# A change to a kernel

A Trainium2 kernel in Tile for eight cores. Each change is traced through the code before it is run; then its result is given, and at the end why.

## The inputs

From the reference program:

~~~python
kernel_name = 'mk_macaron_d1_jaxref_r8_b66e17'
~~~

The reference program's inputs, by name, type and shape, before any split over the cores:

~~~text
L0_attn_x: bfloat16 [4, 512, 128]
L0_attn_ln1_g: bfloat16 [128]
L0_attn_ln1_b: bfloat16 [128]
L0_attn_wq: bfloat16 [128, 128]
L0_attn_wk: bfloat16 [128, 128]
L0_attn_wv: bfloat16 [128, 128]
L0_attn_wo: bfloat16 [128, 128]
L0_attn_ln2_g: bfloat16 [128]
L0_attn_ln2_b: bfloat16 [128]
L0_attn_w1: bfloat16 [128, 512]
L0_attn_w2: bfloat16 [512, 128]
L0_ffn_router_W: bfloat16 [128, 8]
L0_ffn_router_b: bfloat16 [8]
L0_ffn_W1: bfloat16 [8, 128, 512]
L0_ffn_b1: bfloat16 [8, 512]
L0_ffn_W2: bfloat16 [8, 512, 128]
L0_ffn_b2: bfloat16 [8, 128]
~~~

## The kernel

This version passes the check below.

~~~python
from concourse import mybir, bass
from concourse.libnrt import PhysicalAddress, logical_to_physical_core_id, get_dma_mask_from_physical
BF = mybir.dt.bfloat16
F32 = mybir.dt.float32
U32 = mybir.dt.uint32
I8 = mybir.dt.int8
ALU = mybir.AluOpType
ACT = mybir.ActivationFunctionType
AX = mybir.AxisListType
POOL = mybir.EngineType.Pool
D, E, FF, H, T = 128, 8, 512, 16, 128
EPS = 1e-5
EPS2 = EPS * EPS / (1.0 + EPS)
STT = ["f00", "f01", "a0", "a1", "b0", "b1", "f10", "f11"]
LN2 = 0.6931471805599453
PE = mybir.EngineType.PE
CONF = {"00": "AADADADD", "01": "AADADADD", "10": "AADADADD", "11": "AADADADD"}
DSET = {q: frozenset(e for e in range(8) if c[e] == "D") for q, c in CONF.items()}
DSETS = sorted({tuple(sorted(d)) for d in DSET.values() if d})
BSET = {e for c in CONF.values() for e in range(8) if c[e] == "B"}
ORDER = """
mx00 rd1 stf10 eq0 Yz103 Yz105 hz0040 ones iota rch1 qiu11 z002 pq1 z110 yg0110 accb10 mva0 rsa1 z106 u11 pk1 pq0
acc0000 z004 mvf10 u01 hz1152 yg1110 x2a1 aT0 accb01 yg0100 g00 yg0112 kvr0 hz1012 mou01 out1 mvf11 z003 ex10'
gaTu11 aw1g ix11 Yz017 mvb1 hz1040 hz0100 sm10 rsf10 b1pad7 hz0032 xT00 stf11 hz0030 mou11 kvp0 Yz003 rsf01
pb2e24672 hz1102 lnT0 hz1100 Ta0 hz1150 pr10 Yz006 mva1 pqT1 ix10 cen gc1 acc1110 moa0 gb00 yg0002 rsf00 mx01 gT01
Yz117 wkvq lp01 stb0 vqP1 acc1100 hz0002 buP ident32 hz1000 yg1112 yg1010 hz1020 mou10 nrmf01 gau00 hz0152 nd0 mvb0
yg1000 rsa0 accb00 lg00 z101 hz0112 Tb1 z007 hz0160 wkvqP x2T0 accb11 pr00 qiu00 yg0010 Yz102 nrmf10 kP0 kvs1 Yz112
sm11 pr11 pb2e2467 pr01 ix01 Tf11 ix00 Yz000 x20 x21 gc0 To1 Yz001 acc0012 Yz111 rsh0 qiu01 at0 acc0002 x1h0 nb1
x1T1 kvp1 oh10 Yz104 GTu11 z116 Yz007 ex11 z010 Yz016 To0 hz1120 b1t yg0012 Ta1 x1h1 mou00 gaTu10 hz1160 Tf10 ex11'
z014 bkvqP mob0 mask nm00 rd0 gau01 b1pad2 Yz106 nde0 sm00 u00 stb1 Yz002 x3s_1 z016 z012 Tq1 kvs0 Tb0 gau10 hz1030
g01 lg11 z000 ve1 z113 ek0 x1_1 nrmh0 qiu10 gaTu00 acc0010 z111 kvr1 aT1 gb01 q1 z005 Yz011 hz1110 gau11 yg1100
Yz115 out0 xT01 hz0120 acc1112 z006 x2h0 nrmf11 Yz004 hz1130 b1pad6 hz0110 hz1132 eq1 k1 gT11 at1 yo1 pk0 z013 rsb0
GTu01 GTu10 nrmh1 mx10 hz1060 hz1112 acc1010 Yz116 sta0 pb2e24676 kP1 Yz113 gp11 ve0 x1T0 Yz005 acc1002 yg1102
hz0050 bb0 acc1012 pqT0 hz1032 x1hf1 nrmf00 b2e2467 hz1052 sta1 stf00 yo0 x1s0 acc1102 nm01 pb2e24677 k0 x1_0 x2T1
hz0020 nde1 hz0000 hz0070 x2a0 hz0170 GTu00 lp00 mx11 z104 pb2e24674 bb1 dl11 z112 oh01 mvf01 ex10 bkvq hz1050 vqP0
x3s_0 lp11 x1s1 Yz100 Tq0 acc0110 yg0000 z114 gp01 lnpT oh11 gelu gp00 gT00 hz0150 u10 Yz110 Yz114 Tf00 z015
acc0112 mob1 x1hf0 Yz107 gp10 x2h1 Yz012 hz1140 hz0052 lg10 z100 hz0012 Yz013 hz0140 rsh1 yg1002 m0 hz1002 lp10
yg1012 xT11 b1tp acc1000 Yz101 z102 aw1gP mvf00 yg0102 z107 hz0010 gaTu01 nd1 lg01 xT10 stf01 z017 oh00 hm moa1
hz1170 z001 dl10 acc0100 z011 sm01 z103 hz0132 z105 Tf01 Yz015 gT10 q0 z117 ek1 bu10 rsf11 rsb1 Yz014 rch0 acc0102
b1pad4 hz0102 hz0060 Yz010 hz1010 hz1070 hz0130 z115
"""
HOLD = False
def input_shard_spec():
    return {"L0_attn_x": ("core_a", ("core_b", "hbm"), None)}
def _phys(arm, rank):
    lg = arm.logical - arm.logical % 8 + rank
    return logical_to_physical_core_id(lg, arm.node_id_4, trn_type="TRN2")
def _transfer(src, dst, core, mask, sem):
    pa = PhysicalAddress.from_phys(core)
    return bass.RemoteDMATransfer(
        dma_engine_mask=mask, srcs=[src],
        dsts=[bass.Dst(dst, rid=pa.rid, pnc=pa.pnc, write_sem=sem.sem)])
def send_group(cc, arm, src, dst, ranks, sem, per):
    ps = _phys(arm, arm.logical % 8)
    taken, out = 0, []
    for r in ranks:
        pd = _phys(arm, r)
        free = get_dma_mask_from_physical(ps, pd) & ~taken
        mine = [e for e in range(16) if free >> e & 1][:per]
        assert len(mine) == per
        m = sum(1 << e for e in mine)
        taken |= m
        out.append(_transfer(src, dst, pd, m, sem))
    cc.remote_dma_fused(out)
def send_home(cc, arm, halves, sem):
    r = arm.logical % 8
    if r == 0:
        return
    ps, pd = _phys(arm, r), _phys(arm, 0)
    legal = [e for e in range(16) if get_dma_mask_from_physical(ps, pd) >> e & 1]
    home = [1 << legal[(2 * r + k) % len(legal)] for k in (0, 1)]
    cc.remote_dma_fused([_transfer(src, dst, pd, m, sem) for (src, dst), m in zip(halves, home)] +
                        [_transfer(*halves[0], ps, 0xFFFF & ~sum(home), sem)])
PE_NS = 0.52
def pe(n, cols):
    return n * max(cols * PE_NS, 26)
def dve(n, src="p", acc=1.0):
    return ((62 if src == "p" else 66) + n / acc) / 0.96
def act(n, src="p", ptr=0):
    return ((61 if src == "p" else 112) + n) / 1.2 + 93 * ptr
LAT = {("D", "D"): 127, ("D", "P"): 175, ("D", "G"): 155, ("D", "A"): 150,
       ("P", "D"): 196, ("P", "A"): 196, ("P", "G"): 196, ("P", "P"): 0,
       ("A", "A"): 130, ("A", "D"): 152, ("A", "P"): 190, ("A", "G"): 150,
       ("G", "D"): 70, ("G", "A"): 70, ("G", "P"): 100, ("G", "G"): 100}
class Op:
    def __init__(self, alts, deps, alloc, uses, bonus):
        self.alts, self.deps, self.alloc, self.uses, self.bonus = alts, deps, alloc, uses, bonus
        self.outs, self.extra, self.after, self.shared = [], 0, 0, False
        self.eng = self.fn = self.start = self.end = None
class Sched:
    CAP = {"z": 4, "s": 4, "y": 2, "m": 2, "a": 3}
    LONG, LONG_CAP = "yma", 6
    def __init__(self, n):
        self.free = [(0.0, b) for b in range(n)]
        self.held = dict.fromkeys(self.CAP, 0)
        self.ops, self.made, self.bonus, self.names = [], {}, 0, {}
        self.bank_of, self.users, self.cls, self.last = {}, {}, {}, {}
    def at(self, token, ns):
        self.made[token] = ns
    def alias(self, token, *others):
        all_ = []
        for t in (token, *others):
            m = self.made.get(t, [])
            all_ += m if isinstance(m, list) else [m]
        self.made[token] = all_
    def op(self, alts, rd=(), wr=(), alloc=None, cls=None, uses=(), extra=0):
        deps = []
        for t in rd:
            m = self.made[t]
            deps += m if isinstance(m, list) else [m]
        o = Op(alts, [d for d in deps if isinstance(d, Op)], alloc, list(uses), self.bonus)
        o.after = max([d for d in deps if not isinstance(d, Op)], default=0)
        o.extra = extra
        for d in o.deps:
            d.outs.append(o)
        for t in wr:
            self.made[t] = o
        if alloc:
            self.cls[alloc] = cls
            o.uses.append(alloc)
        for u in o.uses:
            self.users.setdefault(u, []).append(o)
        n = self.names[wr[0]] = self.names.get(wr[0], 0) + 1
        o.name = wr[0] + "'" * (n - 1)
        self.ops.append(o)
        return o
    def ranks(self):
        for o in reversed(self.ops):
            own = min(a[1] for a in o.alts) + o.extra
            o.path = own + max([d.path + 160 for d in o.outs], default=0)
            o.bonus = max([o.bonus] + [d.bonus for d in o.outs if not d.shared])
            o.base = -(o.path + o.bonus)
    def run(self, order="", hold=False):
        self.ranks()
        place = {m: i for i, m in enumerate(order.split())}
        for o in self.ops:
            o.rank = place.get(o.name, o.base)
        clock = {"P": 4150.0, "D": 2000.0, "A": 2300.0, "G": 2700.0}
        left = list(self.ops)
        wants = [o for o in left if o.alloc]
        t = 0.0
        def ready(o, e):
            r = o.after
            for d in o.deps:
                if d.end is None:
                    return None
                r = max(r, d.end + d.extra + LAT[d.eng, e])
            for u in o.uses:
                eng, end = self.last.get(u, (e, 0))
                if eng != e:
                    r = max(r, end + LAT[eng, e])
            if o.alloc:
                c = self.cls[o.alloc]
                if not self.free or self.held[c] >= self.CAP[c] or (
                        c in self.LONG and sum(self.held[k] for k in self.LONG) >= self.LONG_CAP):
                    return None
                r = max(r, min(self.free)[0])
                if len(self.free) == 1 and any(w.rank < o.rank and all(d.end is not None for d in w.deps)
                                               for w in wants):
                    return None
            return r
        while left:
            nxt = []
            for e in "PDAG":
                if clock[e] > t + 1e-6:
                    nxt.append(clock[e])
                    continue
                best, soon = None, []
                for o in left:
                    mine = [a for a in o.alts if a[0] == e]
                    if not mine:
                        continue
                    r = ready(o, e)
                    if r is None:
                        continue
                    if r > t + 1e-6:
                        nxt.append(r)
                        if len(o.alts) == 1:
                            soon.append((r, o.rank))
                        continue
                    if len(o.alts) > 1 and any(
                            a[0] != e and max(clock[a[0]], ready(o, a[0])) + a[1] < t + mine[0][1] - 1 for a in o.alts):
                        nxt.append(t + 20)
                        continue
                    if best is None or o.rank < best[0].rank:
                        best = (o, mine[0])
                if best and not (hold and any(w < best[0].rank and r < t + 0.6 * best[1][1] for r, w in soon)):
                    o, a = best
                    o.eng, o.fn, o.start, o.end = e, a[2], t, t + a[1]
                    clock[e] = o.end
                    left.remove(o)
                    nxt.append(o.end)
                    if o.alloc:
                        b = min(self.free)
                        self.free.remove(b)
                        self.held[self.cls[o.alloc]] += 1
                        self.bank_of[o.alloc] = b[1]
                        wants.remove(o)
                    for u in o.uses:
                        self.last[u] = (e, o.end)
                        if all(x.end is not None for x in self.users[u]):
                            self.held[self.cls[u]] -= 1
                            self.free.append((max(x.end for x in self.users[u]) + 150, self.bank_of[u]))
            later = [n for n in nxt if n > t + 1e-6]
            if left:
                assert later, [o.uses for o in left][:10]
                t = min(later)
        self.ops.sort(key=lambda o: o.start)
        return self.ops
    def keep_warm(self, fn, first, gap=330, ns=270):
        held = []
        for name, b in self.bank_of.items():
            us = self.users[name]
            held.append((b, min(u.start for u in us) - 50, max(u.end for u in us) + 150))
        pes = [o for o in self.ops if o.eng == "P"]
        new, t = [], first
        for o in pes + [None]:
            if o is None:
                break
            while t > 0 and o.start - t >= gap:
                ok = [b for b in range(8) if not any(h[0] == b and h[1] < t + ns and h[2] > t for h in held)]
                if ok:
                    d = Op([], [], None, [], 0)
                    d.eng, d.start, d.end, d.fn = "P", t, t + ns, (lambda b=ok[-1]: fn(b))
                    new.append(d)
                t += ns
            t = max(t, o.end)
        self.ops = sorted(self.ops + new, key=lambda o: o.start)
        return self.ops
def kernel(tc, ins, outs):
    nc = tc.nc
    x, out = ins["L0_attn_x"], outs[0]
    I = {k[3:]: v for k, v in ins.items()}
    V, A, G, P = nc.vector, nc.scalar, nc.gpsimd, nc.tensor
    with (
        tc.sbuf_pool(name="const", bufs=1) as cp,
        tc.psum_pool(name="ps", bufs=1) as pp,
    ):
        banks = [pp.tile([128, 512], F32, name=f"bank{i}") for i in range(8)]
        S = Sched(8)
        def sb(name, shape, dt=F32):
            return cp.tile(shape, dt, name=name)
        def bank(name, dt=F32):
            b = banks[S.bank_of[name]][:]
            return b if dt == F32 else b.bitcast(dt)
        xb = sb("xb", [T, 2, D], BF)
        w1 = sb("w1", [D, E, FF], BF)
        w2 = sb("w2", [128, E, 4, D], BF)
        b1n = sb("b1n", [128, FF], BF)
        rw = sb("rw", [D, E], BF)
        rb = sb("rb", [T, E], BF)
        b2n = sb("b2n", [128, D], BF)
        V.memset(b1n[:].bitcast(F32), 0.0)
        V.memset(b2n[:].bitcast(F32), 0.0)
        wqkv = sb("wqkv", [D, 3, D], BF)
        lnp = sb("lnp", [4, D], BF)
        wo = sb("wo", [D, D], BF)
        aw1 = sb("aw1", [D, FF], BF)
        aw2 = sb("aw2", [128, 4, D], BF)
        tiny = sb("tiny", [128, 1])
        G.memset(tiny[:], 0.0)
        stt = sb("stt", [T, 8, 9])
        w1d = I["ffn_W1"].rearrange("e d f -> d e f")
        w2d = I["ffn_W2"].rearrange("e (p c) d -> p e c d", c=4)
        for k, e in enumerate((nc.sync, A)):
            e.dma_start(out=xb[64 * k:64 * k + 64], in_=x.rearrange("b (a s) d -> s a b d", s=2)[k])
        A.activation(tiny[:], tiny[:], ACT.Exp)
        A.dma_start(out=rw[:], in_=I["ffn_router_W"][:, :])
        A.dma_start(out=b1n[:E], in_=I["ffn_b1"][:, :])
        for k in range(0, E, 2):
            nc.sync.dma_start(out=w1[:, k:k + 2, :], in_=w1d[:, k:k + 2, :])
            if k == 0:
                A.dma_start(out=rb[:], in_=I["ffn_router_b"][None, :].broadcast_to([T, E]))
                A.dma_start(out=b2n[:E], in_=I["ffn_b2"][:, :])
            nc.sync.dma_start(out=w2[:, k:k + 2], in_=w2d[:, k:k + 2])
        for i, n in enumerate(("wk", "wv", "wq")):
            nc.sync.dma_start(out=wqkv[:, i, :], in_=I["attn_" + n][:, :])
        for i, n in enumerate(("ln1_g", "ln1_b", "ln2_g", "ln2_b")):
            nc.sync.dma_start(out=lnp[i:i + 1, :], in_=I["attn_" + n][None, :])
        nc.sync.dma_start(out=wo[:], in_=I["attn_wo"][:, :])
        nc.sync.dma_start(out=aw1[:], in_=I["attn_w1"][:, :])
        nc.sync.dma_start(out=aw2[:], in_=I["attn_w2"].rearrange("(c p) d -> p c d", p=128))
        S.at("x", 2460)
        for k in range(4):
            S.at(f"w1{k}", 3500 + 1600 * k)
            S.at(f"w2{k}", 4300 + 1600 * k)
        for n, ns in (("b1n", 3600), ("rw", 2600), ("rb", 4300), ("b2n", 5100), ("wqkv", 9700), ("lnp", 10300),
                      ("wo", 11200), ("aw1", 11800), ("aw2", 12200)):
            S.at(n, ns)
        ident = sb("ident", [128, 128], BF)
        nhalf = sb("nhalf", [128, 1])
        neg1 = sb("neg1", [128, 1])
        ee = sb("ee", [128, E])
        one = sb("one", [128, 3, 128], BF)
        oneb = sb("oneb", [128, 128], BF)
        junk = sb("junk", [128, 512], BF)
        iota8 = sb("iota8", [T, E], U32)
        b1t = sb("b1t", [128, E, 4])
        nb1 = sb("nb1", [128, E, 4], BF)
        b1pad = {e: sb(f"b1pad{e}", [128, 4, 128], BF) for d in DSETS for e in d}
        sel = sb("sel", [128, E, T], BF)
        hm = sb("hm", [128, H])
        mask = sb("mask", [128, D + H])
        ident32 = sb("ident32", [128, 128])
        cen = sb("cen", [128, 128], BF)
        gc = [sb(f"gc{i}", [128, 128], BF) for i in range(2)]
        bb = [sb(f"bb{i}", [128, 128], BF) for i in range(2)]
        wkvq = sb("wkvq", [D, 3, D], BF)
        bkvq = sb("bkvq", [T, 3, D])
        aw1g = sb("aw1g", [D, FF], BF)
        bu10 = sb("bu10", [T, FF])
        eps_row = sb("eps_row", [128, D + H])
        one32 = sb("one32", [128, 128])
        b2e = {d: sb("b2e" + "".join(map(str, d)), [128, D], BF) for d in DSETS}
        ohs = {f"{w}{t}": sb(f"oh{w}{t}", [T, 128], BF) for w in range(2) for t in range(2)}
        gbs = [sb(f"gb{t}", [T, 128], BF) for t in range(2)]
        lnT = sb("lnT", [128, 4])
        kvs = [sb(f"kvs{t}", [128, D + H], BF) for t in range(2)]
        kvr = [sb(f"kvr{t}", [128, 4, D + H], BF) for t in range(2)]
        yo = [sb(f"yo{t}", [T, D], BF) for t in range(2)]
        og = [sb(f"og{t}", [T, 4, 2, D], BF) for t in range(2)]
        ve = [sb(f"ve{t}", [T, D + H], BF) for t in range(2)]
        with tc.manual_schedule():
            V.memset(junk[:].bitcast(F32), 0.0)
            G.memset(stt[:], 0.0)
            G.memset(stt[:, :, 8:9], D * EPS)
            G.memset(stt[:, 2:4, 8:9], D * EPS2)
            for t in range(2):
                V.memset(og[t][:].rearrange("p a b c -> p (a b c)").bitcast(F32), 0.0)
            for o in (*gbs, *ohs.values()):
                V.memset(o[:].bitcast(F32), 0.0)
            V.memset(nhalf[:], -0.5)
            V.memset(neg1[:], -1.0)
            V.memset(ee[:], 2.718281828459045)
            G.memset(ident[:], 0.0)
            G.affine_select(out=ident[:], in_=ident[:], compare_op=ALU.not_equal, fill=1.0,
                            base=0, pattern=[[-1, 128]], channel_multiplier=1)
            for _ in range(8):
                P.matmul(banks[7][:], lhsT=junk[:, 0:128], rhs=junk[:], start=True, stop=True)
        seen = {}
        def passes(key, total, ap, pairs):
            for l, r in pairs:
                n = seen[key] = seen.get(key, 0) + 1
                P.matmul(ap, lhsT=l, rhs=r, start=n == 1, stop=n == total)
        def pe_op(n, cols, fn, **k):
            return S.op([("P", pe(n, cols), fn)], **k)
        def ve_op(ns, fn, **k):
            return S.op([("D", ns, fn)], **k)
        def copy_op(o, name, n, dt=F32, p=128, scale=None, **k):
            src = lambda: bank(name, dt)[:p, :n]
            return S.op([("D", dve(n), lambda: V.tensor_copy(out=o, in_=src())),
                         ("A", act(n), lambda: A.copy(o, src()))], uses=[name], **k)
        def relu_op(o, name, n, **k):
            src = lambda: bank(name)[:, :n]
            return S.op([("D", dve(n), lambda: V.tensor_scalar(out=o, in0=src(), scalar1=0.0, scalar2=None, op0=ALU.max)),
                         ("A", act(n), lambda: A.activation(o, src(), ACT.Relu))], uses=[name], **k)
        def stats(key, src, tok, uses=()):
            st, mv = stt[:, STT.index(key), :], sb("mv" + key, [T, 2])
            ve_op(202, lambda: V.bn_stats(out=st[:, :6], in_=src()), rd=[tok], wr=["st" + key], uses=uses)
            ve_op(75, lambda: V.bn_aggr(out=mv[:], in_=st), rd=["st" + key], wr=["mv" + key])
            return mv
        def rstd(key, mv, mvtok, more=None):
            r = sb("rs" + key, [T, 1])
            c = mv[:, 1:2]
            if more:
                c = sb("rc" + key, [T, 1])[:]
                ve_op(69, lambda: V.tensor_scalar(out=c, in0=mv[:, 1:2], scalar1=more, scalar2=None, op0=ALU.add),
                      rd=[mvtok], wr=["rc" + key])
            S.op([("G", 505, lambda: G.tensor_tensor(out=r[:], in0=c, in1=nhalf[:], op=ALU.pow))],
                 rd=["rc" + key if more else mvtok], wr=["rs" + key])
            return r
        def norm(key, src, tok, mv, mvtok, r, rtok, dt, pool=False, uses=()):
            o = sb("nrm" + key, [T, D], dt)
            f = lambda eng: lambda: eng.tensor_scalar(out=o[:], in0=src(), scalar1=mv[:, 0:1], scalar2=r[:],
                                                      op0=ALU.subtract, op1=ALU.mult)
            alts = [("D", 256, f(V))] + ([("G", 763, f(G))] if pool else [])
            S.op(alts, rd=[tok, mvtok, rtok], wr=["nrm" + key], uses=uses)
            return o
        def transposed(key, src, tok):
            pe_op(1, 128, lambda: P.transpose(out=bank("T" + key, BF)[:, :128], in_=src[:], identity=ident[:]),
                  rd=[tok], wr=["T" + key], alloc="T" + key, cls="s")
        def gains(i, later):
            S.op([("D", 110, lambda: V.tensor_scalar(out=gc[i][:], in0=cen[:], scalar1=lnT[:, 2 * i:2 * i + 1],
                                                     scalar2=10.0 if i else (1.0 + EPS) ** -0.5,
                                                     op0=ALU.mult, op1=ALU.mult))], rd=["cen", "lnT0"] + later, wr=[f"gc{i}"])
            S.op([("G", 250, lambda: G.tensor_copy(out=bb[i][:], in_=lnT[:, 2 * i + 1:2 * i + 2].broadcast_to([128, 128])))],
                 rd=["lnT0"] + later, wr=[f"bb{i}"])
        def mlp_weights():
            gains(1, ["kvs0"])
            pe_op(1, 512, lambda: P.matmul(bank("aw1g")[:], lhsT=gc[1][:], rhs=aw1[:], start=True, stop=True),
                  rd=["gc1", "aw1"], wr=["aw1gP"], alloc="aw1g", cls="s")
            copy_op(aw1g[:], "aw1g", 512, rd=["aw1gP"], wr=["aw1g"])
            pe_op(1, 512, lambda: P.matmul(bank("bu")[:], lhsT=bb[1][:], rhs=aw1[:], start=True, stop=True),
                  rd=["bb1", "aw1"], wr=["buP"], alloc="bu", cls="s")
            S.op([("D", dve(512), lambda: V.tensor_scalar(out=bu10[:], in0=bank("bu"), scalar1=10.0, scalar2=None, op0=ALU.mult)),
                  ("A", act(512), lambda: A.activation(bu10[:], bank("bu"), ACT.Copy, scale=10.0))],
                 rd=["buP"], wr=["bu10"], uses=["bu"])
        def consts():
            S.bonus = 0
            def b1_t():
                for c in range(4):
                    P.transpose(out=bank("b1t", BF)[:, c * E:(c + 1) * E], in_=b1n[:E, c::4], identity=ident[:E, :E])
            pe_op(4, 32, b1_t, rd=["b1n"], wr=["b1tp"], alloc="b1t", cls="s")
            ve_op(98, lambda: V.tensor_copy(out=b1t[:].rearrange("p e c -> p c e"),
                                            in_=bank("b1t", BF)[:, :32].rearrange("p (c e) -> p c e", e=E)),
                  rd=["b1tp"], wr=["b1t"], uses=["b1t"])
            ve_op(85, lambda: V.tensor_scalar(out=nb1[:], in0=b1t[:], scalar1=-1.0, scalar2=None, op0=ALU.mult),
                  rd=["b1t"], wr=["nb1"])
            for e in b1pad:
                def pad(e=e):
                    G.memset(b1pad[e][:].rearrange("p b c -> p (b c)").bitcast(F32), 0.0)
                    G.tensor_copy(out=b1pad[e][:, :, e], in_=b1t[:, e, :])
                S.op([("G", 350, pad)], rd=["b1t"], wr=[f"b1pad{e}"])
            if BSET:
                S.op([("D", 1100, lambda: V.tensor_copy(out=sel[:], in_=ident[:, :E].unsqueeze(2).broadcast_to([128, E, T])))],
                     wr=["sel"])
            def late_ones():
                for tile_, v in ((oneb[:], 1.0), (one[:, 0, :], 1.0 / 128), (one[:, 1, :], 0.0), (one[:, 2, :], 1.0 / 128),
                                 (one32[:], 1.0), (eps_row[:, 0:D], 0.0), (eps_row[:, D:], 1e-6 / 128)):
                    G.memset(tile_, v)
            S.op([("G", 900, late_ones)], rd=["rsf01"], wr=["ones"])
            S.op([("G", 80, lambda: G.iota(iota8[:], pattern=[[1, E]], base=0, channel_multiplier=0))],
                 rd=["rsf01"], wr=["iota"])
            def head_mask():
                G.memset(hm[:], 1.0)
                G.affine_select(out=hm[:], in_=hm[:], compare_op=ALU.is_ge, fill=0.0,
                                base=0, pattern=[[-8, H]], channel_multiplier=1)
                G.affine_select(out=hm[:], in_=hm[:], compare_op=ALU.is_ge, fill=0.0,
                                base=7, pattern=[[8, H]], channel_multiplier=-1)
                for t in range(2):
                    G.memset(ve[t][:, D:], 1.0)
            S.op([("G", 750, head_mask)], rd=["rsf01"], wr=["hm"])
            S.op([("G", 260, lambda: G.tensor_copy(out=mask[:, 0:D].rearrange("p (h e) -> p h e", e=8),
                                                   in_=hm[:].unsqueeze(2).broadcast_to([128, H, 8])))], rd=["hm"], wr=["m0"])
            S.op([("G", 110, lambda: G.tensor_copy(out=mask[:, D:], in_=hm[:]))], rd=["m0"], wr=["mask"])
            pe_op(1, 128, lambda: P.transpose(out=bank("lnp", BF)[:, :4], in_=lnp[:], identity=ident[:4, :4]),
                  rd=["lnp"], wr=["lnpT"], alloc="lnp", cls="s")
            ve_op(69, lambda: V.tensor_copy(out=lnT[:], in_=bank("lnp", BF)[:, :4]), rd=["lnpT"], wr=["lnT0"], uses=["lnp"])
            S.op([("G", 250, lambda: G.tensor_copy(out=ident32[:], in_=ident[:]))], rd=["rsf01"], wr=["ident32"])
            S.op([("D", 102, lambda: V.tensor_scalar(out=cen[:], in0=ident[:], scalar1=-1.0 / D, scalar2=None,
                                                     op0=ALU.add))], rd=["nb1"], wr=["cen"])
            gains(0, [])
            flat = lambda t: t[:].rearrange("p a b -> p (a b)")
            def b_kvq():
                P.matmul(bank("bkvq")[:, :384], lhsT=oneb[:], rhs=flat(one), start=True, stop=False)
                P.matmul(bank("bkvq")[:, :384], lhsT=bb[0][:], rhs=flat(wqkv), start=False, stop=True)
            pe_op(1, 384, lambda: P.matmul(bank("wkvq")[:, :384], lhsT=gc[0][:], rhs=flat(wqkv), start=True, stop=True),
                  rd=["gc0", "wqkv"], wr=["wkvqP"], alloc="wkvq", cls="s")
            copy_op(flat(wkvq), "wkvq", 384, rd=["wkvqP"], wr=["wkvq"])
            pe_op(2, 384, b_kvq, rd=["bb0", "wqkv", "ones"], wr=["bkvqP"], alloc="bkvq", cls="s")
            copy_op(flat(bkvq), "bkvq", 384, rd=["bkvqP"], wr=["bkvq"])
        def ffn_in(t, src, tok, w, uses=()):
            q = f"{w}{t}"
            mv = stats("f" + q, src, tok, uses)
            r = rstd("f" + q, mv, "mvf" + q)
            xn = norm("f" + q, src, tok, mv, "mvf" + q, r, "rsf" + q, BF, uses=uses)
            transposed("f" + q, xn, "nrmf" + q)
            xT = sb("xT" + q, [D, T], BF)
            copy_op(xT[:], "Tf" + q, 128, BF, rd=["Tf" + q], wr=["xT" + q])
            return xT, xn
        def ffn(t, src, tok, w, otile, otok, xT, xn):
            q = f"{w}{t}"
            conf, masked = CONF[q], [e for e in range(E) if CONF[q][e] == "M"]
            lg, mx = sb("lg" + q, [T, E]), sb("mx" + q, [T, 8])
            ix, oh = sb("ix" + q, [T, 8], U32), ohs[q]
            ex, sm, pr, nm = sb("ex" + q, [T, E]), sb("sm" + q, [T, 1]), sb("pr" + q, [T, 1]), sb("nm" + q, [T, 1])
            gT = sb("gT" + q, [128, T], BF)
            pe_op(1, 8, lambda: P.matmul(bank("lp" + q)[:, :E], lhsT=xT[:], rhs=rw[:], start=True, stop=True),
                  rd=["xT" + q, "rw"], wr=["lp" + q], alloc="lp" + q, cls="s")
            ve_op(77, lambda: V.tensor_tensor(out=lg[:], in0=bank("lp" + q)[:, :E], in1=rb[:], op=ALU.add),
                  rd=["lp" + q, "rb"], wr=["lg" + q], uses=["lp" + q])
            ve_op(77, lambda: V.max(out=mx[:], in_=lg[:]), rd=["lg" + q], wr=["mx" + q])
            ve_op(77, lambda: V.max_index(out=ix[:], in_max=mx[:], in_values=lg[:]), rd=["mx" + q, "lg" + q], wr=["ix" + q])
            ve_op(77, lambda: V.tensor_tensor(out=oh[:, :E], in0=iota8[:], in1=ix[:, 0:1].broadcast_to([T, E]),
                                              op=ALU.is_equal), rd=["ix" + q, "iota"], wr=["oh" + q])
            oh32 = sb("ohf" + q, [T, E])
            if masked:
                ve_op(77, lambda: V.tensor_tensor(out=oh32[:], in0=iota8[:], in1=ix[:, 0:1].broadcast_to([T, E]),
                                                  op=ALU.is_equal), rd=["ix" + q, "iota"], wr=["ohf" + q])
            if w == 0:
                S.op([("G", 151, lambda: G.tensor_scalar(out=nm[:], in0=mx[:, 0:1], scalar1=-1.0, scalar2=LN2,
                                                         op0=ALU.mult, op1=ALU.add))], rd=["mx" + q], wr=["nm" + q])
                S.op([("A", 286, lambda: A.activation(ex[:], lg[:], ACT.Exp, bias=nm[:], accum_out=sm[:]))],
                     rd=["nm" + q, "lg" + q], wr=["sm" + q])
            else:
                dl = sb("dl" + q, [T, E])
                S.op([("G", 200, lambda: G.tensor_scalar(out=dl[:], in0=lg[:], scalar1=mx[:, 0:1], scalar2=LN2,
                                                         op0=ALU.subtract, op1=ALU.add))], rd=["mx" + q, "lg" + q], wr=["dl" + q])
                for i in (0, 4):
                    S.op([("G", 980, lambda i=i: G.tensor_tensor(out=ex[:, i:i + 4], in0=ee[:, i:i + 4],
                                                                 in1=dl[:, i:i + 4], op=ALU.pow))],
                         rd=["dl" + q] + (["ex" + q] if i else []), wr=["ex" + q])
                ve_op(75, lambda: V.reduce_sum(out=sm[:], in_=ex[:], axis=AX.X), rd=["ex" + q], wr=["sm" + q])
            ve_op(75, lambda: V.reciprocal(out=pr[:], in_=sm[:]), rd=["sm" + q], wr=["pr" + q])
            g, gtok, gb = oh, "oh" + q, oh
            if w == 0:
                g, gb, gtok = sb("g" + q, [T, E]), gbs[t], "g" + q
                ve_op(73, lambda: V.tensor_scalar(out=g[:], in0=oh[:, :E], scalar1=pr[:], scalar2=None, op0=ALU.mult),
                      rd=["oh" + q, "pr" + q], wr=["g" + q])
                S.op([("G", 150, lambda: G.tensor_copy(out=gb[:, :E], in_=g[:]))], rd=["g" + q], wr=["gb" + q])
            pe_op(1, 128, lambda: P.transpose(out=bank("gp" + q, BF)[:, :T], in_=gb[:], identity=ident[:]),
                  rd=["gb" + q if w == 0 else gtok], wr=["gp" + q], alloc="gp" + q, cls="s")
            copy_op(gT[:], "gp" + q, T, BF, rd=["gp" + q], wr=["gT" + q])
            ohT, ohtok = gT, "gT" + q
            if w == 0 and masked:
                ohT, ohtok = sb("ohT" + q, [128, T], BF), "ohT" + q
                transposed("oh" + q, oh, "oh" + q)
                copy_op(ohT[:], "Toh" + q, T, BF, rd=["Toh" + q], wr=["ohT" + q])
            hm_ = sb("hM" + q, [128, 4, T], BF)
            if masked:
                xm = sb("xm" + q, [D, E, T], BF)
                for j in masked[::2]:
                    xk, X = sb(f"xk{q}{j}", [T, 2, D], BF), f"xk{q}{j}"
                    def mask_x(j=j, xk=xk):
                        for i in range(2):
                            V.tensor_scalar(out=xk[:, i, :], in0=xn[:], scalar1=oh32[:, j + i:j + i + 1], scalar2=None,
                                            op0=ALU.mult)
                    ve_op(220, mask_x, rd=["nrmf" + q, "ohf" + q], wr=[X])
                    def t_x(xk=xk, X=X):
                        for i in range(2):
                            P.transpose(out=bank(X, BF)[:, i * T:(i + 1) * T], in_=xk[:, i, :], identity=ident[:])
                    pe_op(2, 128, t_x, rd=[X], wr=["T" + X], alloc=X, cls="s")
                    copy_op(xm[:, j:j + 2, :].rearrange("p a b -> p (a b)"), X, 2 * T, BF, rd=["T" + X], wr=["m" + X])
                for i in range(2):
                    Z = f"zM{q}{i}"
                    def l1m(Z=Z, i=i):
                        for c in range(2):
                            a = bank(Z)[:, c * T:(c + 1) * T]
                            for e in masked:
                                P.matmul(a, lhsT=w1[:, e, 2 * i + c::4], rhs=xm[:, e, :], start=e == masked[0], stop=False)
                            P.matmul(a, lhsT=b1n[:, 2 * i + c::4], rhs=ohT[:], start=False, stop=True)
                    pe_op(2 * len(masked) + 2, 128, l1m, rd=[f"mxk{q}{j}" for j in masked[::2]] + [ohtok, "b1n"] +
                          [f"w1{e // 2}" for e in masked], wr=[Z], alloc=Z, cls="z")
                    relu_op(hm_[:, 2 * i:2 * i + 2, :].rearrange("p a b -> p (a b)"), Z, 2 * T, rd=[Z], wr=["h" + Z])
            for half in range(2):
                ytok = []
                Y = f"y{q}{half}"
                for i in range(2) if half * 4 in masked else ():
                    ytok.append(f"YM{q}{half}{i}")
                    def l2m(i=i, Y=Y, half=half):
                        for c in (2 * i, 2 * i + 1):
                            P.matmul(bank(Y), lhsT=hm_[:, c, :], rhs=w2[:, 4 * half:4 * half + 4, c, :], start=c == 0, stop=c == 3)
                    pe_op(2, 512, l2m, rd=[f"hzM{q}{i}", f"w2{2 * half}", f"w2{2 * half + 1}"] + ([ytok[0]] if i else []),
                          wr=[ytok[-1]], **(dict(uses=[Y]) if i else dict(alloc=Y, cls="y")))
                for k in range(4) if half * 4 not in masked else ():
                    e = half * 4 + k
                    Z = f"z{q}{e}"
                    h = sb(f"h{q}{e}", [128, 4, T], BF)
                    B = conf[e] == "B"
                    def l1(Z=Z, e=e, B=B):
                        for c in range(4):
                            a = bank(Z)[:, c * T:(c + 1) * T]
                            P.matmul(a, lhsT=w1[:, e, c::4], rhs=xT[:], start=True, stop=not B)
                            if B:
                                P.matmul(a, lhsT=b1n[:, c::4], rhs=sel[:, e, :], start=False, stop=True)
                    pe_op(8 if B else 4, 128, l1, rd=["xT" + q, f"w1{e // 2}"] + (["b1n", "sel"] if B else []), wr=[Z],
                          alloc=Z, cls="z")
                    parts = [f"h{Z}0"]
                    if conf[e] == "D":
                        ve_op(dve(4 * T), lambda Z=Z, h=h, e=e: V.tensor_tensor(
                            out=h[:], in0=bank(Z).rearrange("p (c t) -> p c t", t=T),
                            in1=nb1[:, e, :].unsqueeze(2).broadcast_to([128, 4, T]), op=ALU.max),
                            rd=[Z, "nb1"], wr=[f"h{Z}0"], uses=[Z])
                    elif B:
                        relu_op(h[:].rearrange("p a b -> p (a b)"), Z, 4 * T, rd=[Z], wr=[f"h{Z}0"])
                    else:
                        for c0 in (0, 2):
                            def relu(Z=Z, h=h, c0=c0, e=e):
                                for c in (c0, c0 + 1):
                                    A.activation(h[:, c, :], bank(Z)[:, c * T:(c + 1) * T], ACT.Relu, bias=b1t[:, e, c:c + 1])
                            S.op([("A", 2 * act(T, "p", 1), relu)], rd=[Z, "b1t"], wr=[f"h{Z}{c0}"], uses=[Z])
                        parts.append(f"h{Z}2")
                    ytok.append(f"Y{Z}")
                    def l2(h=h, e=e, k=k, Y=Y):
                        for c in range(4):
                            P.matmul(bank(Y)[:, k * D:(k + 1) * D], lhsT=h[:, c, :], rhs=w2[:, e, c, :],
                                     start=c == 0, stop=c == 3)
                    pe_op(4, 128, l2, rd=parts + [f"w2{e // 2}"] + ([ytok[0]] if k else []), wr=[f"Y{Z}"],
                          **(dict(alloc=Y, cls="y") if k == 0 else dict(uses=[Y])))
                for j in (0, 2):
                    yg = sb(f"yg{q}{half}{j}", [T, 2, D], BF)
                    def gate_v(yg=yg, Y=Y, j=j, half=half):
                        V.tensor_tensor(out=yg[:], in0=bank(Y)[:, j * D:(j + 2) * D].rearrange("p (k d) -> p k d", d=D),
                                        in1=g[:, half * 4 + j:half * 4 + j + 2].unsqueeze(2).broadcast_to([T, 2, D]),
                                        op=ALU.mult)
                    S.op([("D", dve(2 * D), gate_v)], rd=ytok + [gtok], wr=[f"yg{q}{half}{j}"], uses=[Y])
                    pe_op(2, 128, lambda yg=yg: passes("acc" + q, 10 - w, bank("acc" + q)[:, :D], [
                        (ident[:], yg[:, i, :]) for i in range(2)]), rd=[f"yg{q}{half}{j}"] + ([f"acc{q}00"] if half + j else []),
                        wr=[f"acc{q}{half}{j}"],
                        **(dict(alloc="acc" + q, cls="a") if half + j == 0 else dict(uses=["acc" + q])))
            b2s, b2tok = b2n, "b2n"
            if DSET[q]:
                d = tuple(sorted(DSET[q]))
                b2s, b2tok = b2e[d], "b2e" + "".join(map(str, d))
                if b2tok not in S.made:
                    B = "p" + b2tok
                    pe_op(1, 128, lambda: passes(B, 4 * len(d) + 1, bank(B)[:, :D], [(ident[:], b2n[:])]),
                          rd=["b2n"], wr=[B], alloc=B, cls="a")
                    for e in d:
                        pe_op(4, 128, lambda e=e: passes(B, 4 * len(d) + 1, bank(B)[:, :D], [
                            (b1pad[e][:, c, :], w2[:, e, c, :]) for c in range(4)]),
                            rd=[B, f"b1pad{e}", f"w2{e // 2}"], wr=[f"{B}{e}"], uses=[B])
                    copy_op(b2s[:], B, D, rd=[f"{B}{e}" for e in d], wr=[b2tok])
            pe_op(1, 128, lambda: passes("acc" + q, 10 - w, bank("acc" + q)[:, :D], [(gT[:], b2s[:])]),
                  rd=["gT" + q, b2tok, f"acc{q}00"], wr=[f"accb{q}"], uses=["acc" + q])
            done = [f"acc{q}{h}{j}" for h in (0, 1) for j in (0, 2)] + [f"accb{q}"]
            if w == 0:
                o = pe_op(1, 128, lambda: passes("acc" + q, 10, bank("acc" + q)[:, :D], [(ident[:], xb[:, t, :])]),
                          rd=[f"acc{q}00"], wr=[otok], uses=["acc" + q])
                for n in done:
                    S.alias(otok, n)
            else:
                ve_op(263, lambda: V.scalar_tensor_tensor(out=otile[:], in0=bank("acc" + q)[:, :D], scalar=pr[:],
                                                          in1=src, op0=ALU.mult, op1=ALU.add),
                      rd=done + ["pr" + q, tok], wr=[otok], uses=["acc" + q])
        def attention(t):
            q, X = f"{t}", f"acc0{t}"
            tok = f"x1_{t}"
            src = lambda: bank(X)[:, :D]
            x1h, x1T, x1 = sb("x1h" + q, [T, D], BF), sb("x1T" + q, [D, T], BF), sb("x1" + q, [T, D])
            copy_op(x1h[:], X, D, rd=[tok], wr=["x1h" + q])
            mv = stats("a" + q, src, tok, [X])
            copy_op(x1[:], X, D, rd=[tok, "st" + "a" + q], wr=["x1s" + q])
            transposed("a" + q, x1h, "x1h" + q)
            copy_op(x1T[:], "Ta" + q, 128, BF, rd=["Ta" + q], wr=["x1T" + q])
            r2 = rstd("a" + q, mv, "mva" + q)
            pe_op(1, 128, lambda: P.matmul(bank("k" + q)[:, :D], lhsT=x1T[:], rhs=wkvq[:, 0, :], start=True, stop=True),
                  rd=["x1T" + q, "wkvq"], wr=["kP" + q], alloc="k" + q, cls="z")
            pe_op(1, 256, lambda: P.matmul(bank("vq" + q)[:, :2 * D], lhsT=x1T[:],
                                           rhs=wkvq[:, 1:3, :].rearrange("p a b -> p (a b)"), start=True, stop=True),
                  rd=["x1T" + q, "wkvq"], wr=["vqP" + q], alloc="vq" + q, cls="z")
            def scaled(nm, o, src_bank, at, i):
                ve_op(230, lambda: V.scalar_tensor_tensor(out=o, in0=bank(src_bank)[:, at:at + D], scalar=r2[:],
                                                          in1=bkvq[:, i, :], op0=ALU.mult, op1=ALU.add),
                      rd=["kP" + q if i == 0 else "vqP" + q, "rsa" + q, "bkvq"], wr=[nm + q], uses=[src_bank])
            def phi(nm, k1):
                ex, o = sb(f"e{nm}{q}", [T, D]), sb(f"p{nm}{q}", [T, D], BF)
                S.op([("A", act(128, "s", 1), lambda: A.activation(ex[:], k1[:], ACT.Exp, bias=neg1[:]))],
                     rd=[nm + q], wr=[f"e{nm}{q}"])
                ve_op(202, lambda: V.scalar_tensor_tensor(out=o[:], in0=ex[:], scalar=1.0, in1=k1[:],
                                                          op0=ALU.min, op1=ALU.max),
                      rd=[f"e{nm}{q}", nm + q], wr=[f"p{nm}{q}"])
                return o
            k1, q1 = sb("k1" + q, [T, D]), sb("q1" + q, [T, D])
            scaled("k", k1[:], "k" + q, 0, 0)
            scaled("ve", ve[t][:, :D], "vq" + q, 0, 1)
            scaled("q", q1[:], "vq" + q, D, 2)
            pk = phi("k", k1)
            pe_op(1, 144, lambda: P.matmul(bank("kvp" + q)[:, :D + H], lhsT=pk[:], rhs=ve[t][:], start=True, stop=True),
                  rd=["pk" + q, "ve" + q], wr=["kvp" + q], alloc="kvp" + q, cls="s")
            ve_op(219, lambda: V.tensor_tensor(out=kvs[t][:], in0=bank("kvp" + q)[:, :D + H], in1=mask[:], op=ALU.mult),
                  rd=["kvp" + q, "mask"], wr=["kvs" + q], uses=["kvp" + q])
            S.op([("G", 300, lambda: exchange(t))], rd=["kvs" + q], wr=["kvr" + q], extra=1700)
            pq_, pq = phi("q", q1), sb("pqT" + q, [D, T], BF)
            transposed("q" + q, pq_, "pq" + q)
            copy_op(pq[:], "Tq" + q, 128, BF, rd=["Tq" + q], wr=["pqT" + q])
            r1 = rstd("h" + q, mv, "mva" + q, EPS - EPS2)
            hf = norm("h" + q, lambda: x1[:], "x1s" + q, mv, "mva" + q, r1, "rsh" + q, F32, pool=True)
            x1hf = sb("x1hf" + q, [T, D])
            S.op([("G", 409, lambda: G.tensor_tensor(out=x1hf[:], in0=x1[:], in1=hf[:], op=ALU.add))],
                 rd=["x1s" + q, "nrmh" + q], wr=["x1hf" + q])
            if t == 1:
                S.op([("A", 1450, lambda: A.activation(tiny[:], tiny[:], ACT.Gelu_apprx_tanh))],
                     rd=["eq0", "eq1", "ek0", "ek1", "sm00", "sm01"], wr=["gelu"]).shared = True
            return hf, x1hf, pq
        def attention_out(t, hf, x1hf, pq, x3):
            q = f"{t}"
            pe_op(4, 144, lambda: P.matmul(bank("nd" + q)[:, :D + H], lhsT=one32[:], rhs=eps_row[:], start=True, stop=False),
                  rd=["pqT" + q, "ones"], wr=["nde" + q], alloc="nd" + q, cls="a")
            def mm_nd():
                for s in range(4):
                    P.matmul(bank("nd" + q)[:, :D + H], lhsT=pq[:], rhs=kvr[t][:, s, :], start=False, stop=s == 3)
            pe_op(4, 144, mm_nd, rd=["kvr" + q, "pqT" + q, "nde" + q], wr=["nd" + q], uses=["nd" + q])
            rd, at = sb("rd" + q, [T, H]), sb("at" + q, [T, D], BF)
            ve_op(165, lambda: V.reciprocal(out=rd[:], in_=bank("nd" + q)[:, D:D + H]), rd=["nd" + q], wr=["rd" + q],
                  uses=["nd" + q])
            ve_op(202, lambda: V.tensor_tensor(out=at[:].rearrange("p (h e) -> p h e", e=8),
                                               in0=bank("nd" + q)[:, :D].rearrange("p (h e) -> p h e", e=8),
                                               in1=rd[:].unsqueeze(2).broadcast_to([T, H, 8]), op=ALU.mult),
                  rd=["rd" + q], wr=["at" + q], uses=["nd" + q])
            transposed("o" + q, at, "at" + q)
            aT = sb("aT" + q, [D, T], BF)
            copy_op(aT[:], "To" + q, 128, BF, rd=["To" + q], wr=["aT" + q])
            pe_op(4, 128, lambda: passes("x2" + q, 2, bank("x2" + q)[:, :D], [(ident32[:], hf[:])]),
                  rd=["ident32", "nrmh" + q, "pqT" + q], wr=["x2a" + q], alloc="x2" + q, cls="a")
            pe_op(1, 128, lambda: passes("x2" + q, 2, bank("x2" + q)[:, :D], [(aT[:], wo[:])]),
                  rd=["aT" + q, "wo", "x2a" + q], wr=["x2" + q], uses=["x2" + q])
            M = "mo" + q
            pe_op(4, 128, lambda: passes(M, 6, bank(M)[:, :D], [(ident32[:], x1hf[:])]),
                  rd=["ident32", "x1hf" + q, "x2a" + q], wr=["moa" + q], alloc=M, cls="m")
            pe_op(1, 128, lambda: passes(M, 6, bank(M)[:, :D], [(aT[:], wo[:])]),
                  rd=["aT" + q, "wo", "moa" + q], wr=["mob" + q], uses=[M])
            src = lambda: bank("x2" + q)[:, :D]
            x2h, x2T = sb("x2h" + q, [T, D], BF), sb("x2T" + q, [D, T], BF)
            copy_op(x2h[:], "x2" + q, D, rd=["x2" + q], wr=["x2h" + q])
            mv = stats("b" + q, src, "x2" + q, ["x2" + q])
            transposed("b" + q, x2h, "x2h" + q)
            copy_op(x2T[:], "Tb" + q, 128, BF, rd=["Tb" + q], wr=["x2T" + q])
            r = rstd("b" + q, mv, "mvb" + q)
            qi, ga, gaT = sb("qi" + q, [T, FF], I8), sb("ga" + q, [T, FF], BF), sb("gaT" + q, [128, 4, T], BF)
            for h in range(2):
                U, W = f"u{q}{h}", slice(256 * h, 256 * h + 256)
                pe_op(1, 256, lambda U=U, W=W: P.matmul(bank(U)[:, :256], lhsT=x2T[:], rhs=aw1g[:, W], start=True, stop=True),
                      rd=["x2T" + q, "aw1g"], wr=[U], alloc=U, cls="z")
                ve_op(360, lambda U=U, W=W: V.scalar_tensor_tensor(out=qi[:, W], in0=bank(U)[:, :256], scalar=r[:],
                                                                   in1=bu10[:, W], op0=ALU.mult, op1=ALU.add),
                      rd=[U, "rsb" + q, "bu10"], wr=["qi" + U], uses=[U])
                S.op([("A", act(256, "s"), lambda W=W: A.activation(ga[:, W], qi[:, W], ACT.Gelu_apprx_tanh, scale=0.1))],
                     rd=["qi" + U, "gelu"], wr=["ga" + U])
                def t_ga(U=U, W=W):
                    for c in range(2):
                        P.transpose(out=bank("G" + U, BF)[:, c * 128:(c + 1) * 128],
                                    in_=ga[:, W][:, c * 128:(c + 1) * 128], identity=ident[:])
                pe_op(2, 128, t_ga, rd=["ga" + U], wr=["GT" + U], alloc="G" + U, cls="z")
                copy_op(gaT[:, 2 * h:2 * h + 2, :].rearrange("p c t -> p (c t)"), "G" + U, 256, BF, rd=["GT" + U], wr=["gaT" + U])
                pe_op(2, 128, lambda h=h: passes(M, 6, bank(M)[:, :D], [
                    (gaT[:, c, :], aw2[:, c, :]) for c in (2 * h, 2 * h + 1)]), rd=["gaT" + U, "aw2", "mob" + q],
                    wr=["mo" + U], uses=[M])
            S.alias(f"x3_{t}", f"mou{q}0", f"mou{q}1")
            copy_op(x3[:], M, D, rd=[f"x3_{t}"], wr=[f"x3s_{t}"])
        with tc.collective(replica_groups=[list(range(8))],
                           shared_outs=[a[:] for a in (*kvr, *og)], sems=4) as cc:
            sems = cc.sems
            def exchange(t):
                for arm in tc.SwitchCoreId([POOL]):
                    r = arm.logical % 8
                    g = r // 4 * 4
                    send_group(cc, arm, kvs[t][:], kvr[t][:, r - g, :], range(g, g + 4), sems[t], 4)
                cc.wait_inc(sems[t], 16, acquire=[kvr[t][:]])
            def gather(t):
                for k in range(2):
                    nc.sync.dma_start(out=og[t][:64, 0, k, :], in_=yo[t][64 * k:64 * k + 64, :])
                for arm in tc.SwitchCoreId([POOL]):
                    r = arm.logical % 8
                    at = slice(r % 2 * 64, r % 2 * 64 + 64)
                    send_home(cc, arm, [(yo[t][64 * k:64 * k + 64, :], og[t][at, r // 2, k, :]) for k in range(2)], sems[2 + t])
                cc.wait_inc(sems[2 + t], 14, acquire=[og[t][:]])
                ov = out.rearrange("(g t) (j p s) d -> p g t j (s d)", g=2, t=2, j=2, s=2)
                for g, e in enumerate((nc.sync, A if t else nc.sync)):
                    e.dma_start(out=ov[:, g, t], in_=og[t][:, 2 * g:2 * g + 2].rearrange("p j s d -> p j (s d)"))
            x3 = [sb(f"x3{t}", [T, D]) for t in range(2)]
            got, xT = [], []
            for t in range(2):
                S.bonus = 40000 * (1 - t)
                xT.append(ffn_in(t, lambda t=t: xb[:, t, :], "x", 0))
            S.bonus = 0
            consts()
            for t in range(2):
                S.bonus = 40000 * (1 - t)
                ffn(t, None, "x", 0, None, f"x1_{t}", *xT[t])
                got.append(attention(t))
            S.bonus = 40000
            mlp_weights()
            for t in range(2):
                S.bonus = 40000 * (1 - t)
                attention_out(t, *got[t], x3[t])
                S.bonus = 0
                xT2 = ffn_in(t, lambda t=t: bank(f"mo{t}")[:, :D], f"x3_{t}", 1, [f"mo{t}"])
                ffn(t, x3[t][:], f"x3s_{t}", 1, yo[t], f"yo{t}", *xT2)
                S.op([("G", 300, lambda t=t: gather(t))], rd=[f"yo{t}"], wr=[f"out{t}"], extra=5000)
            S.run(ORDER, HOLD)
            order = S.keep_warm(lambda b: P.matmul(banks[b][:], lhsT=junk[:, 0:128], rhs=junk[:], start=True, stop=True), 5000)
            with tc.manual_schedule():
                for o in order:
                    o.fn()
~~~

## The check

Each version is built for the chip and then run in the instruction-level simulator with its race detector on. The run must end, and the outputs must be finite and agree with the reference within bounds. A version can fail by a data race, a semaphore race, a deadlock, NaN or inf, wrong values, a read of memory that it has not written, or a refusal by the build. The simulator fills memory that was never written with NaN and refuses most reads of bytes that still belong to an earlier tile. Tile gives a tile its slot at its first write; tiles of one tag take their slots in the order in which the code first writes them, while other ready work may be reordered; a deadlock over slots is found when the kernel is built. The race detector takes semaphore waits and drains, with what follows from them, as order. Queue order serves between TensorE's matmuls and transposes, except in the row-tile case below; on another engine it does not order a compute instruction's write after an earlier compute instruction's read, whatever the distance. It also counts as data races, when nothing orders them, two engines on one PSUM bank and 32-partition quadrant, reads included; two matmuls from different row tiles of one tiling mode into one bank and quadrant; and two Pool instructions in which different Q7 cores both read or both write the same 16 partitions, the cores being counted from each operand's start partition. A wait on an engine's compute instruction covers its earlier compute instructions. Most reads of SBUF or PSUM bytes last written under another tensor's name are refused, padding included.

## Change 1, to the kernel above

~~~diff
--- before.py
+++ after.py
@@ -64,13 +64,15 @@
     cc.remote_dma_fused(out)
 def send_home(cc, arm, halves, sem):
     r = arm.logical % 8
+    ps, pd = _phys(arm, r), _phys(arm, 0)
     if r == 0:
+        cc.remote_dma_fused([_transfer(src, dst, ps, m, sem) for (src, dst), m in zip(halves, (0x00FF, 0xFF00))])
         return
-    ps, pd = _phys(arm, r), _phys(arm, 0)
     legal = [e for e in range(16) if get_dma_mask_from_physical(ps, pd) >> e & 1]
     home = [1 << legal[(2 * r + k) % len(legal)] for k in (0, 1)]
     cc.remote_dma_fused([_transfer(src, dst, pd, m, sem) for (src, dst), m in zip(halves, home)] +
                         [_transfer(*halves[0], ps, 0xFFFF & ~sum(home), sem)])
+    cc.remote_dma_fused([_transfer(*halves[0], ps, 0xFFFF, sem)])
 PE_NS = 0.52
 def pe(n, cols):
     return n * max(cols * PE_NS, 26)
@@ -262,8 +264,7 @@
         stt = sb("stt", [T, 8, 9])
         w1d = I["ffn_W1"].rearrange("e d f -> d e f")
         w2d = I["ffn_W2"].rearrange("e (p c) d -> p e c d", c=4)
-        for k, e in enumerate((nc.sync, A)):
-            e.dma_start(out=xb[64 * k:64 * k + 64], in_=x.rearrange("b (a s) d -> s a b d", s=2)[k])
+        nc.sync.dma_start(out=xb[:], in_=x.rearrange("b p d -> p b d"))
         A.activation(tiny[:], tiny[:], ACT.Exp)
         A.dma_start(out=rw[:], in_=I["ffn_router_W"][:, :])
         A.dma_start(out=b1n[:E], in_=I["ffn_b1"][:, :])
@@ -288,6 +289,7 @@
                       ("wo", 11200), ("aw1", 11800), ("aw2", 12200)):
             S.at(n, ns)
         ident = sb("ident", [128, 128], BF)
+        perm = sb("perm", [128, 128], BF)
         nhalf = sb("nhalf", [128, 1])
         neg1 = sb("neg1", [128, 1])
         ee = sb("ee", [128, E])
@@ -335,6 +337,7 @@
             G.memset(ident[:], 0.0)
             G.affine_select(out=ident[:], in_=ident[:], compare_op=ALU.not_equal, fill=1.0,
                             base=0, pattern=[[-1, 128]], channel_multiplier=1)
+            V.tensor_copy(out=perm[:].rearrange("p (s a) -> p s a", s=2), in_=ident[:].rearrange("p (a s) -> p s a", s=2))
             for _ in range(8):
                 P.matmul(banks[7][:], lhsT=junk[:, 0:128], rhs=junk[:], start=True, stop=True)
         seen = {}
@@ -454,9 +457,13 @@
             mv = stats("f" + q, src, tok, uses)
             r = rstd("f" + q, mv, "mvf" + q)
             xn = norm("f" + q, src, tok, mv, "mvf" + q, r, "rsf" + q, BF, uses=uses)
-            transposed("f" + q, xn, "nrmf" + q)
+            if w:
+                transposed("f" + q, xn, "nrmf" + q)
+            else:
+                pe_op(1, 128, lambda: P.matmul(bank("Tf" + q)[:, :128], lhsT=xn[:], rhs=perm[:], start=True, stop=True),
+                      rd=["nrmf" + q], wr=["Tf" + q], alloc="Tf" + q, cls="s")
             xT = sb("xT" + q, [D, T], BF)
-            copy_op(xT[:], "Tf" + q, 128, BF, rd=["Tf" + q], wr=["xT" + q])
+            copy_op(xT[:], "Tf" + q, 128, BF if w else F32, rd=["Tf" + q], wr=["xT" + q])
             return xT, xn
         def ffn(t, src, tok, w, otile, otok, xT, xn):
             q = f"{w}{t}"
@@ -605,7 +612,7 @@
                   rd=["gT" + q, b2tok, f"acc{q}00"], wr=[f"accb{q}"], uses=["acc" + q])
             done = [f"acc{q}{h}{j}" for h in (0, 1) for j in (0, 2)] + [f"accb{q}"]
             if w == 0:
-                o = pe_op(1, 128, lambda: passes("acc" + q, 10, bank("acc" + q)[:, :D], [(ident[:], xb[:, t, :])]),
+                o = pe_op(1, 128, lambda: passes("acc" + q, 10, bank("acc" + q)[:, :D], [(perm[:], xb[:, t, :])]),
                           rd=[f"acc{q}00"], wr=[otok], uses=["acc" + q])
                 for n in done:
                     S.alias(otok, n)
@@ -734,7 +741,7 @@
                     r = arm.logical % 8
                     at = slice(r % 2 * 64, r % 2 * 64 + 64)
                     send_home(cc, arm, [(yo[t][64 * k:64 * k + 64, :], og[t][at, r // 2, k, :]) for k in range(2)], sems[2 + t])
-                cc.wait_inc(sems[2 + t], 14, acquire=[og[t][:]])
+                cc.wait_inc(sems[2 + t], 30, acquire=[og[t][:]])
                 ov = out.rearrange("(g t) (j p s) d -> p g t j (s d)", g=2, t=2, j=2, s=2)
                 for g, e in enumerate((nc.sync, A if t else nc.sync)):
                     e.dma_start(out=ov[:, g, t], in_=og[t][:, 2 * g:2 * g + 2].rearrange("p j s d -> p j (s d)"))
~~~

### Trace

1. The hunks, in order.
 (a) `send_home`: rank 0 now sends both of its halves to itself with masks 0x00FF and 0xFF00. Every other rank gains a second fused call that sends `halves[0]` to itself with mask 0xFFFF. It touches `og[t]` and `sems[2 + t]`.
 (b) `xb` is loaded by one DMA in natural token order.
 (c) A new SBUF tile `perm`, [128,128] BF, 256 bytes per partition.
 (d) A vector copy fills `perm` from `ident`.
 (e) `ffn_in` with `w == 0` replaces the transpose by a matmul against `perm`, with F32 output in bank "Tf".
 (f) The residual pass into "acc" uses `perm` as `lhsT`.
 (g) The wait in `gather` goes from 14 to 30.

2. Hunk (b). Before, partition 64k+a of `xb` held token 2a+k of each batch. Now `x.rearrange("b p d -> p b d")` puts token p on partition p. The destination `xb[:]` is [128, 2, 128], the source the same shape, and every element is written once. The partitions are no longer permuted, so everything that relied on the order must now get it from `perm`.

3. Hunk (d). The output view is `perm[p, s*64+a]` and the input view is `ident[p, 2a+s]`. For column j = s*64+a, `perm[p, j]` is 1 exactly where p = 2a+s. Column 0 takes row 0, column 1 takes row 2, column 63 takes row 126, column 64 takes row 1, column 127 takes row 127. The views are both [128, 2, 64] with two free dimensions. `ident` is filled by `G.memset` and `G.affine_select` just before, in program order. Tile's access tracking gives the vector copy a wait on the Pool write, and the matmuls a wait on the copy. `perm` is written in full before its first read.

4. Hunk (e). `P.matmul(bank("Tf" + q)[:, :128], lhsT=xn[:], rhs=perm[:])` gives out[d, j] = sum over p of xn[p, d]·perm[p, j] = xn[2a+s, d]. This is the transposed, permuted xn that the old load gave. Both operands are BF in SBUF. The output is 128 fp32 columns, 512 bytes, inside one 2 KiB bank, with `start=True`. A sum with one nonzero bf16 product is exact in fp32, so the cast to the BF `xT` loses nothing. Is the copy's view right? `BF if w else F32` selects the fp32 view for w = 0, and the `w` = 1 path keeps the BF transpose. The token name "Tf" + q is unchanged, so `ORDER` still places it.

5. Hunk (f). With `lhsT=perm[:]`, out[j, d] = sum over p of perm[p, j]·xb[p, d] = xb[2a+s, d]. That matches the row order of the gated experts, whose tokens are the columns of `xT`. Are statistics or router values still in natural order anywhere downstream? `mv` and `r` for w = 0 are used only in `ffn_in`, in natural order on `xb`, and after that everything but the residual pass, which reads `xb` through `perm`, derives from `xT`. `xn` is otherwise used only under `masked`, and no entry in `CONF` is "M". The passes count for "acc" is still 10. The permutation is consistent.

6. Hunk (g), counts. `exchange` uses four senders with 4 engines each and waits for 16, so each engine contributes 1. Rank 0 in the new code: ranks 1..7 contribute 2 each, 14, and its own two transfers contribute 8 + 8 = 16, in total 30. Rank 5: the first fused call's self transfer uses 16 − 2 = 14 engines, and the new one 16, in total 30. Every core reaches exactly 30, so the wait is neither short nor unreachable. The wait needs all increments, so no early subset can meet it.

7. Hunk (a), the destinations. For rank 0, `r % 2 * 64` is 0 and `r // 2` is 0, so its two self transfers write `og[t][0:64, 0, k, :]` for k = 0 and 1. Who else writes these bytes? `gather` still begins with `nc.sync.dma_start(out=og[t][:64, 0, k, :], in_=yo[t][64 * k:64 * k + 64, :])`, which runs on every core and is not in the diff. On rank 0 the two writers have identical destinations. One is issued from SP, the other from Pool.

8. Is there an order between them? Both read `yo[t]`, which orders each only after the write of `yo[t]`. No printed line makes Pool wait for the SP DMA before the fused call. `cc.wait_inc(sems[2 + t], 30, acquire=[og[t][:]])` comes after the fused call, so an order it gives against the SP DMA comes too late. The Trainium skill's DMA page says that nothing orders DMAs across the 16 engines, and that only a wait on the first one's completion semaphore orders a second. Whether the builder records a fused call's destination as a local write is not shown; the explicit `acquire` suggests that arriving writes are declared there instead. In the passing code rank 0 returned at once, and rank 1 writes partitions 64..127, so no overlap existed.

9. The other ranks. Rank 5: `at` is 64:128, `r // 2` is 2. The first fused call's self transfer writes `og[t][64:128, 2, 0, :]` with 14 engines, and the added call writes the same bytes with 16. Both are issued from Pool back to back with no wait between. The DMA page states that even on one engine and queue a later descriptor's completion does not guarantee an earlier write has finished, and here the split over engines differs. This is a second unordered pair, on seven ranks, for both t = 0 and t = 1. The bytes are equal in both writes, so the values come out right; the check, however, counts the accesses and not the values.

10. Remaining places. Reads of `og[t]` for the output follow the acquire and the SP DMAs, and the semaphore reaches 30 only after all remote writes. `perm` adds 256 bytes per partition, which is small growth. The self masks 0x00FF and 0xFF00 are disjoint and together cover 16 engines, and the passing code already sent to itself on an arbitrary 14-engine mask. No deadlock appears: SP's DMAs wait for `yo[t]` only.

11. Weighing. The permutation hunks hold and the counts agree. What stands out is write against write in `og[t]`: SP against Pool on rank 0, and two Pool remote DMAs on ranks 1..7, with no printed wait between either pair. The values would agree, so the first failure expected is a data race. A pass remains possible if the builder tracks the destinations of fused calls as local writes and orders them.

Verdict before the run: it fails with a data race (chance of passing: 27 in 100).

### Result

The version failed with a data race.

~~~text
concourse.bass_interp.WorkerRaceCondition: Worker process crashed during simulation: 1 (exit code 1), 2 (exit code 1), 3 (exit code 1), 4 (exit code 1), 5 (exit code 1), 6 (exit code 1), 7 (exit code 1), 8 (exit code 1)
Worker 1 raised bass_rust.RaceCondition: Multi-core race on og0_193: prior op issued by core 0, current op issued by core 0 (detected on core 0)
WRITE(og0_193) without proper synchronization with prior op WRITE(og0_193) that updates collective_2_88 to 8, but this WRITE only waited on collective_2_88 >= 0. The current op is SDMA packets on HWDGE queue of SP (qSPDynamicHW) engines 0,1,2,3,4,5,6,7,8,9,10,11,12,13,14,15 (#19 on engine 0).
Prior Instruction I-2064 :  PL RemoteDMAHostgenTriggerAnt wait:S[monotonic_255]>=R[Pool_monotonic_255_cnt] out=[dt.bfloat16@og0_193_set:[[1024, 64], [1, 128]], dt.bfloat16@og0_193_set+128:[[1024, 64], [1, 128]]] in=[dt.bfloat16@yo0_191_set:[[128, 64], [1, 128]], dt.bfloat16@yo0_191_set+8192:[[128, 64], [1, 128]]] local_sem_update=SyncUpdate(sync_type='semaphore', id=120, ant_name='DMAHOSTGEN3_88', update_mode='sem-add-imm', update_value=16, update_reg=None) dma_engine_masks=[255, 65280] alu_ops=[0, 0] n_srcs=[1, 1] n_dsts=[1, 1] dst_core_ids=[4, 4] dst_routing_ids=[0, 0] dst_write_sems=[103, 1 [cut]
Current Instruction I-2053 :  SP DMACopy wait:S[DVE_88]>=127 out=[dt.bfloat16@og0_193_set:[[1024, 64], [1, 128]]] in=[dt.bfloat16@yo0_191_set:[[128, 64], [1, 128]]] queue=qSPDynamicHW mode=Copy oob_is_err=True cce_op=AluOpType.bypass single_packet=False ant_dge_precooked=False  update:S[DMAHW7_88]+=16 layer=timed_kernel
Prior Instruction Traceback:
File "kernel.py", line 772, in kernel
o.fn()
File "kernel.py", line 767, in <lambda>
S.op([("G", 300, lambda t=t: gather(t))], rd=[f"yo{t}"], wr=[f"out{t}"], extra=5000)
File "kernel.py", line 743, in gather
send_home(cc, arm, [(yo[t][6
~~~

## Trying a fix

Steps 7 and 8 found it: on core 0, SP's DMACopy I-2053 and Pool's I-2064, masks 255 and 65280, both write og0_193. The self-send makes the copy redundant, so the copy goes. Step 9's pair goes too: the added call sends halves[1], whose destination is disjoint.

~~~diff
--- before.py
+++ after.py
@@ -73,5 +73,5 @@
     cc.remote_dma_fused([_transfer(src, dst, pd, m, sem) for (src, dst), m in zip(halves, home)] +
                         [_transfer(*halves[0], ps, 0xFFFF & ~sum(home), sem)])
-    cc.remote_dma_fused([_transfer(*halves[0], ps, 0xFFFF, sem)])
+    cc.remote_dma_fused([_transfer(*halves[1], ps, 0xFFFF, sem)])
 PE_NS = 0.52
 def pe(n, cols):
@@ -736,6 +736,4 @@
                 cc.wait_inc(sems[t], 16, acquire=[kvr[t][:]])
             def gather(t):
-                for k in range(2):
-                    nc.sync.dma_start(out=og[t][:64, 0, k, :], in_=yo[t][64 * k:64 * k + 64, :])
                 for arm in tc.SwitchCoreId([POOL]):
                     r = arm.logical % 8
~~~

Each byte of og[t] now has one writer after the memset. Rank 0 gets both its halves by counted self-sends, 8 + 8 + 14 = 30; the others count 14 + 16 = 30. The output DMAs still follow the acquire. On ranks 1 to 7 slot 0 may keep the memset's zeros, which are finite and never reach rank 0. The remaining risk is a second fault around the fused calls or perm that the race hid. Chance of passing: 83 in 100.

The patched version passed the check.

The run confirms that the patched version passes; it was not run on a chip. The patch cures the overlap: it adds no wait and keeps rank 0's self-sends, the counts and `perm`; the call added on ranks 1 to 7 stays, with `halves[1]` in place of `halves[0]`. It gives up the local SP copy. The forecast's "Each byte of og[t] now has one writer" is false: on rank 5 only partitions 64 to 127 of slot 2 are written after the memset. No run tested the `halves[1]` hunk alone.

## Why change 1 failed

The rule that decides the case is in the Trainium skill's DMA page, and the message shows the missing wait: two DMAs on different queues that write the same bytes are not ordered by themselves; a wait on the first DMA's completion orders the second one. `cc.wait_inc` holds later accesses of `og[t]`, and the SP copies stand before it. In the passing kernel these lines were safe because rank 0 returned before sending.

On a chip both writes carry the same bytes from the same `yo[t]`, so the result would be unharmed: only the checker objects.

The trace in hindsight. Steps 7 and 8 decided it. Step 8 left open whether the builder orders a fused call's destination; the message settles that this pair is unordered. Step 10's "SP's DMAs wait for `yo[t]` only" is false: the output DMAs on `nc.sync` read `og[t]` and also wait for the acquired count of 30. The counts of step 6 recompute: 14 + 16 = 30 on rank 0 and 14 + 16 = 30 on rank 5.

Step 9's second overlap, `halves[0]` sent twice on ranks 1 to 7, is not shown in the printed message and was not run alone. The patched version lacks it, because the added call now sends `halves[1]`.

To carry over. When a core begins sending to itself through a collective, look for a local DMA that already fills that destination. A `cc.wait_inc` placed after both writers orders neither against the other.
